# A change to a kernel

A Trainium2 kernel in Tile for eight cores. Each change is traced through the code before it is run; then its result is given, and at the end why.

## The inputs

From the reference program:

~~~python
kernel_name = 'mk_flamingo_gated_d1_seqx_r2_026acd'
~~~

The reference program's inputs, by name, type and shape, before any split over the cores:

~~~text
x: bfloat16 [2, 1024, 2048]
ctx_4096: bfloat16 [2, 2048, 2048]
g_xattn: bfloat16 [1]
g_ffn: bfloat16 [1]
L0_xattn_x1_scale: bfloat16 [1]
L0_xattn_x1_zp: bfloat16 [1]
L0_xattn_x2_scale: bfloat16 [1]
L0_xattn_x2_zp: bfloat16 [1]
L0_ffn_U: bfloat16 [2048, 512]
L0_ffn_S: bfloat16 [512]
L0_ffn_V: bfloat16 [2048, 512]
~~~

## The kernel

This version passes the check below.

~~~python
import concourse.bass as bass
import concourse.tile as tile
from concourse import mybir
from concourse.libnrt import get_dma_mask_from_physical, logical_to_physical_core_id
from concourse.masks import make_identity
F32 = mybir.dt.float32
BF16 = mybir.dt.bfloat16
F16 = mybir.dt.float16
ALU = mybir.AluOpType
ACT = mybir.ActivationFunctionType
ENG = mybir.EngineType
POOL = ENG.Pool
P = 128
D = 2048
TOK = 512
NT = TOK // P
KT = D // P
KH = KT // 2
C = 1024
NB = C // 512
CK = C // P
R = 512
RK = R // P
OFF = 1024.0
EPS = 1e-5
GROUPS = [list(range(8))]
def input_shard_spec():
    return {
        "x": ("core_a", ("core_b", "hbm"), None),
        "ctx_4096": ("core_a", None, "hbm"),
        "L0_ffn_U": ("hbm", ("core_a", "core_b")),
        "L0_ffn_V": ("hbm", None),
        "L0_ffn_S": (("core_a", "core_b"),),
    }
def kernel(tc, ins, outs):
    nc = tc.nc
    x, ctx = ins["x"], ins["ctx_4096"]
    U, S, V = ins["L0_ffn_U"], ins["L0_ffn_S"], ins["L0_ffn_V"]
    out = outs[0]
    with (
        tc.tile_pool(name="const", bufs=1) as cp,
        tc.tile_pool(name="big", bufs=1) as bp,
        tc.tile_pool(name="work", bufs=2) as wp,
        tc.tile_pool(name="small", bufs=2) as mp,
        tc.tile_pool(name="pmm", bufs=4, space=bass.MemoryType.PSUM) as pmm,
        tc.tile_pool(name="ptr", bufs=2, space=bass.MemoryType.PSUM) as ptr,
        tc.tile_pool(name="ph", bufs=1, space=bass.MemoryType.PSUM) as ph,
    ):
        xo = [bp.tile([P, D], BF16, name=f"xo{j}") for j in range(2)]
        xr = [bp.tile([P, 2 * C], BF16, name=f"xr{j}") for j in range(2)]
        q1T = [[bp.tile([P, 2 * KH * P], F16, name=f"q1T{j}_{f}") for f in range(2)] for j in range(2)]
        q2 = [bp.tile([P, C], F16, name=f"q2_{i}") for i in range(KT)]
        vt = bp.tile([P, CK, R], BF16, name="vt")
        cs = cp.tile([P, RK], F32, name="cs")
        rsum = [bp.tile([P, 2], F32, name=f"rsum{j}") for j in range(2)]
        part = [cp.tile([P, 2], F32, name=f"part{j}") for j in range(2)]
        cs_peer = bp.tile([P, RK], F32, name="cs_peer")
        ut = bp.tile([P, CK, P], BF16, name="ut")
        uT = bp.tile([P, RK * C], BF16, name="uT")
        recv = [bp.tile([P, 8, C], BF16, name=f"recv{t}") for t in range(NT)]
        peer = [bp.tile([P, R // 2 + 2], F32, name=f"peer{t}") for t in range(NT)]
        sc1 = cp.tile([P, 2], BF16, name="sc1")
        sc2 = cp.tile([P, 2], BF16, name="sc2")
        sc3 = cp.tile([P, 2], BF16, name="sc3")
        f1 = cp.tile([P, 4], F32, name="f1")
        f2 = cp.tile([P, 4], F32, name="f2")
        nz1 = cp.tile([P, 1], F32, name="nz1")
        th = cp.tile([P, 2], F32, name="th")
        coef = cp.tile([P, 2], F32, name="coef")
        sv = cp.tile([P, 1], BF16, name="sv")
        sg = cp.tile([P, 1], F32, name="sg")
        epst = cp.tile([P, 1], F32, name="epst")
        warm = cp.tile([P, 1], F32, name="warm")
        ident = cp.tile([P, P], F16, name="ident")
        identb = cp.tile([P, P], BF16, name="identb")
        onesb = cp.tile([P, P], BF16, name="onesb")
        dummy = cp.tile([P, 512], F16, name="dummy")
        ps, xbs, x1s, sums_, x1Ts, pays, hss = {}, {}, {}, {}, {}, {}, {}
        def stats(j):
            st = mp.tile([P, 4, 6], F32, name="st")
            for i in range(4):
                nc.vector.bn_stats(st[:, i, :], xo[j][:, i * 512:(i + 1) * 512])
            mv = mp.tile([P, 2], F32, name="mv")
            nc.vector.bn_aggr(mv[:], st[:])
            rs = mp.tile([P, 3], F32, name="rs")
            nc.scalar.activation(rs[:, 0:1], mv[:, 1:2], ACT.Sqrt, bias=epst[:])
            return mv, rs
        def chain(mv, rs):
            nc.vector.reciprocal(rs[:, 0:1], rs[:, 0:1])
            nc.vector.tensor_tensor(rs[:, 1:2], rs[:, 0:1], f1[:, 2:3], op=ALU.mult)
            nc.vector.scalar_tensor_tensor(rs[:, 2:3], in0=mv[:, 0:1], scalar=rs[:, 1:2], in1=f1[:, 3:4], op0=ALU.mult, op1=ALU.subtract)
        def affine(i, act):
            src = q2[i][:].bitcast(BF16)
            if act:
                nc.scalar.activation(q2[i][:], src, ACT.Identity, scale=f2[:, 2:3], bias=f2[:, 3:4])
            else:
                nc.vector.tensor_scalar(q2[i][:], src, f2[:, 2:3], f2[:, 3:4], op0=ALU.mult, op1=ALU.add)
        def clip(dst, src):
            nc.vector.tensor_scalar(dst, src, OFF, OFF + 255.0, op0=ALU.max, op1=ALU.min)
        def q1s(t, i):
            at = (t % 2) * C + (i % KH) * P
            return q1T[t // 2][i // KH][:, at:at + P]
        def mm(t, i, ns=range(NB)):
            if t not in ps:
                ps[t] = {}
            for n in ns:
                if i == 0:
                    ps[t][n] = pmm.tile([P, 512], F32, name="mm")
                nc.tensor.matmul(ps[t][n][:], lhsT=q1s(t, i), rhs=q2[i][:, n * 512:(n + 1) * 512], start=(i == 0), stop=(i == KT - 1))
        def xbias(t):
            bias = mp.tile([P, 1], F32, name="bias")
            nc.vector.tensor_tensor(bias[:], rsum[t // 2][:, t % 2:t % 2 + 1], coef[:, 1:2], op=ALU.mult)
            xbs[t] = wp.tile([P, C], F32, name="xb")
            nc.scalar.activation(xbs[t][:], xr[t // 2][:, (t % 2) * C:(t % 2 + 1) * C], ACT.Identity, bias=bias[:])
        def evac1(t, n):
            if n == 0:
                x1s[t] = wp.tile([P, C], BF16, name="x1", bufs=3)
                sums_[t] = mp.tile([P, 2 * NB], F32, name="sums", bufs=3)
            sl = slice(n * 512, (n + 1) * 512)
            nc.vector.scalar_tensor_tensor(x1s[t][:, sl], in0=ps[t][n][:], scalar=coef[:, 0:1], in1=xbs[t][:, sl], op0=ALU.mult, op1=ALU.add, accum_out=sums_[t][:, 2 * n:2 * n + 1])
        def tx1(t, n):
            if n == 0:
                x1Ts[t] = wp.tile([P, CK, P], BF16, name="x1T")
            pt = ptr.tile([P, 4, P], BF16, name="pt")
            for j in range(4):
                nc.tensor.transpose(pt[:, j, :], x1s[t][:, (n * 4 + j) * P:(n * 4 + j + 1) * P], identb[:])
            nc.scalar.copy(x1Ts[t][:, n * 4:(n + 1) * 4, :], pt[:])
        def squares(t, n):
            junk = wp.tile([P, 512], BF16, name="junk", bufs=1)
            nc.scalar.activation(junk[:], x1s[t][:, n * 512:(n + 1) * 512], ACT.Square, accum_out=sums_[t][:, 2 * n + 1:2 * n + 2])
        def keep_warm(n):
            wps = ptr.tile([P, 512], F32, name="pt")
            for _ in range(n):
                nc.tensor.matmul(wps[:], lhsT=dummy[:, 0:P], rhs=dummy[:], start=True, stop=True)
        hps = {}
        def ffn1_part(t, rr, kk, whole=True):
            b = 0 if whole else rr[0] // 2
            if (t, b) not in hps:
                hps[t, b] = ph.tile([P, RK, P], F32, name="hp" if b == 0 else "pr")
            for r in rr:
                for k in kk:
                    first = k == 0 and (whole or r == rr[0])
                    last = k == CK - 1 and (whole or r == rr[-1])
                    nc.tensor.matmul(hps[t, b][:, r, :], lhsT=vt[:, k, r * P:(r + 1) * P], rhs=x1Ts[t][:, k, :], start=first, stop=last)
        def pay_part(t, rr, whole=True):
            if t not in pays:
                pays[t] = wp.tile([P, R // 2 + 2], F32, name="pay", bufs=NT)
                nc.vector.tensor_tensor(pays[t][:, R // 2:], sums_[t][:, 0:2], sums_[t][:, 2:4], op=ALU.add)
            a, b = rr[0] * P // 2, (rr[-1] + 1) * P // 2
            return nc.scalar.copy(pays[t][:, a:b].bitcast(BF16), hps[t, 0 if whole else rr[0] // 2][:, rr[0]:rr[-1] + 1, :].rearrange("p a b -> p (a b)"))
        def ffn1(t):
            ffn1_part(t, range(RK), range(CK))
            pay_part(t, range(RK))
        with (
            tc.manual_schedule(engines={ENG.PE, ENG.DVE, ENG.Activation, ENG.SP, ENG.Pool}),
            tc.collective(
                replica_groups=GROUPS,
                shared_outs=[a[:] for a in recv + peer + q1T[0] + q1T[1] + xr + rsum + [uT, cs_peer]],
                sems=4 + 2 + 2 + (NT + 1) + (2 * NT + 1) + 1,
            ) as cc,
        ):
            *free_sems, done = cc.sems
            def places(arm):
                chip = arm.logical - arm.logical % 8
                return arm.logical % 8, [logical_to_physical_core_id(chip + i, arm.node_id_4) for i in range(8)]
            tally = []
            def settle(aps):
                for arm in tc.SwitchCoreId([POOL], n=256):
                    cc.wait_inc(done, sum(c.get(arm.logical % 8, 0) for c in tally), acquire_for_writing=aps, block_collective=True)
            def send(xors, fn, acquire):
                sem = free_sems.pop()
                total, count = None, {}
                tally.append(count)
                for arm in tc.SwitchCoreId([POOL], n=256):
                    r, phys = places(arm)
                    bits = 0
                    for dst, src in fn(r):
                        for xo_ in xors:
                            mask = get_dma_mask_from_physical(phys[r], phys[r ^ xo_])
                            cc.remote_dma(dst, src, remote_sem=sem, pid=phys[r ^ xo_] % 8, routing_id=arm.pa.rid, dma_engine_mask=mask, local_sem=done)
                            bits += mask.bit_count()
                    assert count.setdefault(r, bits) == bits
                    got = len(fn(r)) * sum(get_dma_mask_from_physical(phys[r ^ xo_], phys[r]).bit_count() for xo_ in xors)
                    assert total in (None, got)
                    total = got
                cc.wait_inc(sem, total, acquire=acquire)
            def gather(t, sl):
                sem = free_sems.pop()
                count = {}
                tally.append(count)
                for arm in tc.SwitchCoreId([POOL], n=256):
                    r, phys = places(arm)
                    masks = [get_dma_mask_from_physical(phys[i], phys[0]) for i in range(8)]
                    if r == 0:
                        cc.wait_inc(sem, sum(m.bit_count() for m in masks[1:]), acquire=[recv[t][:, 1:, sl]])
                    else:
                        cc.remote_dma(recv[t][:, r, sl], recv[t][:, 0, sl], remote_sem=sem, pid=phys[0] % 8, routing_id=arm.pa.rid, dma_engine_mask=masks[r], local_sem=done)
                        assert count.setdefault(r, masks[r].bit_count()) == masks[r].bit_count()
            def qpiece(j, p, rs):
                q = wp.tile([P, C], F16, name="q", bufs=4)
                nc.vector.tensor_scalar(q[:], xo[j][:, p * C:(p + 1) * C], rs[:, 1:2], rs[:, 2:3], op0=ALU.mult, op1=ALU.subtract)
                clip(q[:], q[:])
                return q
            def tpiece(j, p, q, split=False):
                pt = ptr.tile([P, C], F16, name="pt")
                for i in range(KH):
                    nc.tensor.transpose(pt[:, i * P:(i + 1) * P], q[:, i * P:(i + 1) * P], ident[:])
                if split:
                    nc.scalar.activation(q1T[j][p][:, bass.ds(slot_act, C // 2)], pt[:, 0:C // 2], ACT.Identity, bias=nz1[:])
                    nc.vector.tensor_scalar(q1T[j][p][:, bass.ds(mid_dve, C // 2)], pt[:, C // 2:], nz1[:], None, op0=ALU.add)
                else:
                    nc.scalar.activation(q1T[j][p][:, bass.ds(slot_act, C)], pt[:], ACT.Identity, bias=nz1[:])
            def spiece(j, p):
                def fn(r):
                    s = (r % 2) * C
                    return [(q1T[j][p][:, s:s + C],) * 2]
                send([1], fn, [q1T[j][p][:]])
            def clip2(i):
                clip(q2[i][:], q2[i][:])
            def qsum(j, p, q):
                junk = wp.tile([P, C], F16, name="qjunk", bufs=1)
                nc.vector.tensor_scalar(junk[:], q[:], f1[:, 3:4], None, op0=ALU.subtract, op1=ALU.add, accum_out=part[j][:, p:p + 1])
            def sres(j):
                def fn(r):
                    s, d = (1 - r % 2) * C, (r % 2) * C
                    return [(xr[j][:, d:d + C], xo[j][:, s:s + C]), (rsum[j][:, r % 2:r % 2 + 1],) * 2]
                nc.vector.tensor_copy(xr[j][:, bass.ds(h_dve, C)], xo[j][:, bass.ds(h_dve, C)])
                nc.vector.tensor_tensor(rsum[j][:, bass.ds(hs_dve, 1)], part[j][:, 0:1], part[j][:, 1:2], op=ALU.add)
                send([1], fn, [xr[j][:], rsum[j][:]])
            def pay_send(t, a, b):
                send([1], lambda r: [(peer[t][:, a:b], pays[t][:, a:b])], [peer[t][:, a:b]])
            def take(t, a, b):
                if t not in hss:
                    hss[t] = (wp.tile([P, R], BF16, name="hs"), mp.tile([P, 4], F32, name="tot"))
                nc.vector.tensor_tensor(hss[t][0][:, 2 * a:2 * b], pays[t][:, a:b].bitcast(BF16), peer[t][:, a:b].bitcast(BF16), op=ALU.add)
            def moments(t):
                tot = hss[t][1]
                nc.vector.tensor_tensor(tot[:, 0:2], pays[t][:, R // 2:], peer[t][:, R // 2:], op=ALU.add)
                nc.vector.tensor_scalar(tot[:, 0:2], tot[:, 0:2], 1.0 / D, None, op0=ALU.mult)
                nc.vector.tensor_tensor(tot[:, 2:3], tot[:, 0:1], tot[:, 0:1], op=ALU.mult)
                nc.vector.tensor_tensor(tot[:, 2:3], tot[:, 1:2], tot[:, 2:3], op=ALU.subtract)
                nc.scalar.activation(tot[:, 2:3], tot[:, 2:3], ACT.Sqrt, bias=epst[:])
                nc.vector.reciprocal(tot[:, 3:4], tot[:, 2:3])
            def receive(t):
                take(t, 0, R // 2)
                moments(t)
            o = out.rearrange("a (b s j p) (h c) -> j s p (a b) h c", b=2, s=2, j=2, p=P, h=2)
            pos = {}
            def ffn2_mm(t, lo, hi, rr):
                if (t, lo) not in pos:
                    pos[t, lo] = pmm.tile([P, 512], F32, name="mm")
                for r in rr:
                    nc.tensor.matmul(pos[t, lo][:, 0:hi - lo], lhsT=hss[t][0][:, r * P:(r + 1) * P], rhs=uT[:, r * C + lo:r * C + hi], start=(r == 0), stop=(r == RK - 1))
            def ffn2_out(t, lo, hi):
                sl = slice(lo, hi)
                nc.vector.scalar_tensor_tensor(recv[t][:, 0, sl], in0=pos[t, lo][:, 0:hi - lo], scalar=hss[t][1][:, 3:4], in1=x1s[t][:, sl], op0=ALU.mult, op1=ALU.add)
                gather(t, sl)
                for h in range(2):
                    nc.sync.dma_start(out=o[t // 2, t % 2, :, :, h, sl], in_=recv[t][:, h::2, sl], cond=is0)
            def ffn2(t, n):
                ffn2_mm(t, n * 512, (n + 1) * 512, range(RK))
                ffn2_out(t, n * 512, (n + 1) * 512)
            def load_x(j, n):
                w = D // n
                for i in range(n):
                    nc.sync.dma_start(out=xo[j][:, i * w:(i + 1) * w], in_=x[0, j * P:(j + 1) * P, i * w:(i + 1) * w])
            def load_c(i):
                nc.sync.dma_start(out=q2[i][:].bitcast(BF16), in_=ctx[0, i * P:(i + 1) * P, :])
            load_x(0, 4)
            def load_s(dst, names):
                for i, nm in enumerate(names):
                    nc.sync.dma_start(out=dst[:, i:i + 1], in_=ins[nm][:].partition_broadcast(P))
            load_s(sc1, ["L0_xattn_x1_scale", "L0_xattn_x1_zp"])
            load_c(0)
            load_s(sc2, ["L0_xattn_x2_scale", "L0_xattn_x2_zp"])
            nc.vector.memset(dummy[:], 0.0)
            nc.vector.memset(epst[:], EPS)
            nc.scalar.activation(warm[:], epst[:], ACT.Sqrt)
            for i in range(1, 8):
                load_c(i)
            pid_act = nc.scalar.partition_id()
            pid_dve = nc.vector.partition_id()
            slot_act = nc.scalar.snap((pid_act % 2) * C)
            h_dve = nc.vector.snap((pid_dve % 2) * C)
            mid_dve = nc.vector.snap((pid_dve % 2) * C + C // 2)
            hs_dve = nc.vector.snap(pid_dve % 2)
            make_identity(nc, ident[:])
            make_identity(nc, identb[:])
            nc.gpsimd.memset(onesb[:], 1.0)
            wps = ph.tile([P, 512], F32, name="hp")
            for _ in range(18):
                nc.tensor.matmul(wps[:], lhsT=dummy[:, 0:P], rhs=dummy[:], start=True, stop=True)
            mv, rs = stats(0)
            nc.vector.tensor_copy(f1[:, 0:2], sc1[:])
            nc.vector.reciprocal(f1[:, 2:3], f1[:, 0:1])
            nc.vector.tensor_scalar(f1[:, 3:4], f1[:, 1:2], OFF, None, op0=ALU.add)
            nc.vector.reciprocal(rs[:, 0:1], rs[:, 0:1])
            nc.vector.tensor_copy(f2[:, 0:2], sc2[:])
            nc.vector.tensor_tensor(rs[:, 1:2], rs[:, 0:1], f1[:, 2:3], op=ALU.mult)
            nc.vector.reciprocal(f2[:, 2:3], f2[:, 0:1])
            nc.vector.scalar_tensor_tensor(rs[:, 2:3], in0=mv[:, 0:1], scalar=rs[:, 1:2], in1=f1[:, 3:4], op0=ALU.mult, op1=ALU.subtract)
            nc.vector.tensor_scalar(f2[:, 3:4], f2[:, 1:2], OFF, None, op0=ALU.add)
            nc.vector.tensor_scalar(nz1[:], f1[:, 3:4], -1.0, None, op0=ALU.mult)
            affine(0, True)
            qa = qpiece(0, 0, rs)
            qb = qpiece(0, 1, rs)
            tpiece(0, 0, qa, True)
            spiece(0, 0)
            nc.vector.memset(q2[8][:, 0:1], 0.0)
            tpiece(0, 1, qb)
            spiece(0, 1)
            keep_warm(6)
            clip2(0)
            affine(1, False)
            clip2(1)
            for i in (2, 4, 6):
                affine(i + 1, True)
                affine(i, False)
                clip2(i)
                if i == 4:
                    qsum(0, 0, qa)
                clip2(i + 1)
            for i in range(8, 12):
                load_c(i)
            nc.sync.dma_start(out=vt[:], in_=V.rearrange("(k p) r -> p k r", p=P))
            load_c(12)
            load_c(13)
            load_x(1, 2)
            load_c(14)
            load_c(15)
            load_s(sc3, ["g_xattn", "g_ffn"])
            nc.sync.dma_start(out=ut[:], in_=U.rearrange("(p k) r -> p k r", p=P))
            nc.sync.dma_start(out=sv[:], in_=S.rearrange("(p o) -> p o", o=1))
            is0 = nc.sync.snap(nc.sync.partition_id() == 0)
            qsum(0, 1, qb)
            sres(0)
            affine(9, True)
            affine(8, False)
            clip2(8)
            affine(10, False)
            clip2(10)
            clip2(9)
            affine(11, True)
            clip2(11)
            blk_act = nc.scalar.snap((pid_act // 2) * C)
            nc.vector.tensor_tensor(coef[:, 0:1], f1[:, 0:1], f2[:, 0:1], op=ALU.mult)
            def both(a, b):
                for i in range(a, b):
                    mm(0, i)
                    mm(1, i)
            both(0, 9)
            pc = ph.tile([P, RK], F32, name="pr")
            for r in range(RK):
                for k in range(CK):
                    nc.tensor.matmul(pc[:, r:r + 1], lhsT=vt[:, k, r * P:(r + 1) * P], rhs=onesb[:, 0:1], start=(r == k == 0), stop=(r == RK - 1 and k == CK - 1))
            nc.scalar.copy(cs[:], pc[:])
            send([1], lambda r: [(cs_peer[:], cs[:])], [cs_peer[:]])
            affine(13, True)
            affine(12, False)
            clip2(12)
            clip2(13)
            both(9, 12)
            mv1, rs1 = stats(1)
            csum = cp.tile([P, RK], BF16, name="csum")
            nc.vector.tensor_tensor(csum[:], cs[:], cs_peer[:], op=ALU.add)
            chain(mv1, rs1)
            diag = cp.tile([P, RK, P], BF16, name="diag")
            nc.vector.tensor_tensor(diag[:], identb[:].unsqueeze(1).to_broadcast([P, RK, P]), csum[:].unsqueeze(2).to_broadcast([P, RK, P]), op=ALU.mult)
            qa = qpiece(1, 0, rs1)
            affine(15, True)
            affine(14, False)
            clip2(14)
            clip2(15)
            qb = qpiece(1, 1, rs1)
            both(12, 13)
            pb = ph.tile([P, R], F32, name="hp")
            nc.tensor.matmul(pb[:], lhsT=onesb[:], rhs=diag[:].rearrange("p a b -> p (a b)"), start=True, stop=True)
            cmr = cp.tile([P, R], BF16, name="cmr")
            nc.scalar.activation(cmr[:], pb[:], ACT.Copy, scale=1.0 / D)
            nc.scalar.activation(th[:], sc3[:], ACT.Tanh)
            nc.scalar.activation(warm[:], epst[:], ACT.Sqrt)
            both(13, 14)
            tpiece(1, 0, qa)
            spiece(1, 0)
            for i in range(14, 16):
                mm(0, i)
            tpiece(1, 1, qb)
            spiece(1, 1)
            for i in range(14, 16):
                mm(1, i)
            nc.vector.tensor_tensor(sg[:], sv[:], th[:, 1:2], op=ALU.mult)
            nc.vector.tensor_tensor(coef[:, 0:1], coef[:, 0:1], th[:, 0:1], op=ALU.mult)
            nc.vector.scalar_tensor_tensor(coef[:, 1:2], in0=coef[:, 0:1], scalar=-1.0, in1=f2[:, 3:4], op0=ALU.mult, op1=ALU.mult)
            xbias(0)
            xbias(1)
            def center(a, b):
                nc.vector.tensor_tensor(vt[:, a:b, :], vt[:, a:b, :], cmr[:].unsqueeze(1).to_broadcast([P, b - a, R]), op=ALU.subtract)
            def block(buf):
                def fn(r):
                    s = (r // 2) * C
                    return [(buf[:, s:s + C],) * 2]
                send([2, 4, 6], fn, [buf[:]])
            center(0, 4)
            pt = ptr.tile([P, CK * P], BF16, name="pt")
            for k in range(CK):
                nc.tensor.transpose(pt[:, k * P:(k + 1) * P], ut[:, k, :], identb[:])
            nc.scalar.activation(uT[:, bass.ds(blk_act, C)].rearrange("p (i k) -> p i k", k=CK), pt[:].rearrange("p (k i) -> p i k", k=CK), ACT.Copy, scale=sg[:])
            block(uT)
            def mms(t, a, b, ns=range(NB)):
                for i in range(a, b):
                    mm(t, i, ns)
            whole = (0, R // 2 + 2)
            evac1(0, 0)
            evac1(0, 1)
            center(4, 8)
            evac1(1, 0)
            evac1(1, 1)
            qsum(1, 0, qa)
            qsum(1, 1, qb)
            sres(1)
            mms(2, 0, 2)
            tx1(0, 0)
            tx1(0, 1)
            squares(0, 0)
            squares(0, 1)
            mms(2, 2, 4)
            ffn1(0)
            pay_send(0, *whole)
            xbias(2)
            mms(2, 4, 6)
            tx1(1, 0)
            tx1(1, 1)
            squares(1, 0)
            squares(1, 1)
            mms(2, 6, 8)
            receive(0)
            ffn1(1)
            pay_send(1, *whole)
            xbias(3)
            mms(2, 8, 10)
            ffn2(0, 0)
            ffn2(0, 1)
            receive(1)
            mms(2, 10, 16)
            evac1(2, 0)
            evac1(2, 1)
            ffn2(1, 0)
            ffn2(1, 1)
            mms(3, 0, 6, [0])
            tx1(2, 0)
            tx1(2, 1)
            squares(2, 0)
            squares(2, 1)
            mms(3, 6, 11, [0])
            ffn1(2)
            pay_send(2, *whole)
            mms(3, 11, 16, [0])
            evac1(3, 0)
            receive(2)
            mms(3, 0, 6, [1])
            tx1(3, 0)
            squares(3, 0)
            ffn2(2, 0)
            mms(3, 6, 12, [1])
            ffn2(2, 1)
            mms(3, 12, 16, [1])
            evac1(3, 1)
            ffn1_part(3, range(2), range(4), False)
            ffn1_part(3, range(2, RK), range(4), False)
            tx1(3, 1)
            keep_warm(1)
            ffn1_part(3, range(2), range(4, CK), False)
            squares(3, 1)
            pay_part(3, range(2), False)
            pay_send(3, 0, P)
            ffn1_part(3, range(2, RK), range(4, CK), False)
            pay_part(3, range(2, RK), False)
            pay_send(3, P, R // 2 + 2)
            keep_warm(9)
            take(3, 0, P)
            take(3, P, R // 2)
            moments(3)
            pieces = [(0, 256), (256, 512), (512, 1024)]
            for lo, hi in pieces:
                ffn2_mm(3, lo, hi, range(2))
            for lo, hi in pieces:
                ffn2_mm(3, lo, hi, range(2, RK))
                ffn2_out(3, lo, hi)
            settle([a[:] for a in q1T[0] + q1T[1] + xo + rsum + [uT, cs] + recv] + [pays[t][:] for t in range(NT)])
~~~

## The check

Each version is built for the chip and then run in the instruction-level simulator with its race detector on. The run must end, and the outputs must be finite and agree with the reference within bounds. A version can fail by a data race, a semaphore race, a deadlock, NaN or inf, wrong values, a read of memory that it has not written, or a refusal by the build. The simulator fills memory that was never written with NaN and refuses most reads of bytes that still belong to an earlier tile. Tile gives a tile its slot at its first write; tiles of one tag take their slots in the order in which the code first writes them, while other ready work may be reordered; a deadlock over slots is found when the kernel is built.

## Change 1, to the kernel above

~~~diff
--- before.py
+++ after.py
@@ -16,6 +16,7 @@
 NT = TOK // P
 KT = D // P
 KH = KT // 2
+KQ = KT // 4
 C = 1024
 NB = C // 512
 CK = C // P
@@ -48,7 +49,7 @@
     ):
         xo = [bp.tile([P, D], BF16, name=f"xo{j}") for j in range(2)]
         xr = [bp.tile([P, 2 * C], BF16, name=f"xr{j}") for j in range(2)]
-        q1T = [[bp.tile([P, 2 * KH * P], F16, name=f"q1T{j}_{f}") for f in range(2)] for j in range(2)]
+        q1T = [[bp.tile([P, 2 * KQ * P], F16, name=f"q1T{j}_{f}") for f in range(4)] for j in range(2)]
         q2 = [bp.tile([P, C], F16, name=f"q2_{i}") for i in range(KT)]
         vt = bp.tile([P, CK, R], BF16, name="vt")
         cs = cp.tile([P, RK], F32, name="cs")
@@ -98,8 +99,8 @@
         def clip(dst, src):
             nc.vector.tensor_scalar(dst, src, OFF, OFF + 255.0, op0=ALU.max, op1=ALU.min)
         def q1s(t, i):
-            at = (t % 2) * C + (i % KH) * P
-            return q1T[t // 2][i // KH][:, at:at + P]
+            at = (t % 2) * KQ * P + (i % KQ) * P
+            return q1T[t // 2][i // KQ][:, at:at + P]
         def mm(t, i, ns=range(NB)):
             if t not in ps:
                 ps[t] = {}
@@ -145,18 +146,18 @@
         def pay_part(t, rr, whole=True):
             if t not in pays:
                 pays[t] = wp.tile([P, R // 2 + 2], F32, name="pay", bufs=NT)
-                nc.vector.tensor_tensor(pays[t][:, R // 2:], sums_[t][:, 0:2], sums_[t][:, 2:4], op=ALU.add)
-            a, b = rr[0] * P // 2, (rr[-1] + 1) * P // 2
+                nc.vector.tensor_tensor(pays[t][:, 0:2], sums_[t][:, 0:2], sums_[t][:, 2:4], op=ALU.add)
+            a, b = 2 + rr[0] * P // 2, 2 + (rr[-1] + 1) * P // 2
             return nc.scalar.copy(pays[t][:, a:b].bitcast(BF16), hps[t, 0 if whole else rr[0] // 2][:, rr[0]:rr[-1] + 1, :].rearrange("p a b -> p (a b)"))
         def ffn1(t):
             ffn1_part(t, range(RK), range(CK))
-            pay_part(t, range(RK))
+            return pay_part(t, range(RK))
         with (
             tc.manual_schedule(engines={ENG.PE, ENG.DVE, ENG.Activation, ENG.SP, ENG.Pool}),
             tc.collective(
                 replica_groups=GROUPS,
                 shared_outs=[a[:] for a in recv + peer + q1T[0] + q1T[1] + xr + rsum + [uT, cs_peer]],
-                sems=4 + 2 + 2 + (NT + 1) + (2 * NT + 1) + 1,
+                sems=6 + 2 + 2 + (NT + 1) + (2 * NT + 1) + 1,
             ) as cc,
         ):
             *free_sems, done = cc.sems
@@ -196,25 +197,28 @@
                     else:
                         cc.remote_dma(recv[t][:, r, sl], recv[t][:, 0, sl], remote_sem=sem, pid=phys[0] % 8, routing_id=arm.pa.rid, dma_engine_mask=masks[r], local_sem=done)
                         assert count.setdefault(r, masks[r].bit_count()) == masks[r].bit_count()
-            def qpiece(j, p, rs):
+            def qaffine(j, p, rs):
                 q = wp.tile([P, C], F16, name="q", bufs=4)
                 nc.vector.tensor_scalar(q[:], xo[j][:, p * C:(p + 1) * C], rs[:, 1:2], rs[:, 2:3], op0=ALU.mult, op1=ALU.subtract)
+                return q
+            def qpiece(j, p, rs):
+                q = qaffine(j, p, rs)
                 clip(q[:], q[:])
                 return q
             def tpiece(j, p, q, split=False):
                 pt = ptr.tile([P, C], F16, name="pt")
                 for i in range(KH):
                     nc.tensor.transpose(pt[:, i * P:(i + 1) * P], q[:, i * P:(i + 1) * P], ident[:])
+                nc.scalar.activation(q1T[j][2 * p][:, bass.ds(slot_act, 512)], pt[:, 0:512], ACT.Identity, bias=nz1[:])
                 if split:
-                    nc.scalar.activation(q1T[j][p][:, bass.ds(slot_act, C // 2)], pt[:, 0:C // 2], ACT.Identity, bias=nz1[:])
-                    nc.vector.tensor_scalar(q1T[j][p][:, bass.ds(mid_dve, C // 2)], pt[:, C // 2:], nz1[:], None, op0=ALU.add)
+                    nc.vector.tensor_scalar(q1T[j][2 * p + 1][:, bass.ds(slot_dve, 512)], pt[:, 512:], nz1[:], None, op0=ALU.add)
                 else:
-                    nc.scalar.activation(q1T[j][p][:, bass.ds(slot_act, C)], pt[:], ACT.Identity, bias=nz1[:])
-            def spiece(j, p):
+                    nc.scalar.activation(q1T[j][2 * p + 1][:, bass.ds(slot_act, 512)], pt[:, 512:], ACT.Identity, bias=nz1[:])
+            def spiece(j, *quarters):
                 def fn(r):
-                    s = (r % 2) * C
-                    return [(q1T[j][p][:, s:s + C],) * 2]
-                send([1], fn, [q1T[j][p][:]])
+                    s = (r % 2) * 512
+                    return [(q1T[j][f][:, s:s + 512],) * 2 for f in quarters]
+                send([1], fn, [q1T[j][f][:] for f in quarters])
             def clip2(i):
                 clip(q2[i][:], q2[i][:])
             def qsum(j, p, q):
@@ -232,10 +236,10 @@
             def take(t, a, b):
                 if t not in hss:
                     hss[t] = (wp.tile([P, R], BF16, name="hs"), mp.tile([P, 4], F32, name="tot"))
-                nc.vector.tensor_tensor(hss[t][0][:, 2 * a:2 * b], pays[t][:, a:b].bitcast(BF16), peer[t][:, a:b].bitcast(BF16), op=ALU.add)
+                nc.vector.tensor_tensor(hss[t][0][:, 2 * a:2 * b], pays[t][:, 2 + a:2 + b].bitcast(BF16), peer[t][:, 2 + a:2 + b].bitcast(BF16), op=ALU.add)
             def moments(t):
                 tot = hss[t][1]
-                nc.vector.tensor_tensor(tot[:, 0:2], pays[t][:, R // 2:], peer[t][:, R // 2:], op=ALU.add)
+                nc.vector.tensor_tensor(tot[:, 0:2], pays[t][:, 0:2], peer[t][:, 0:2], op=ALU.add)
                 nc.vector.tensor_scalar(tot[:, 0:2], tot[:, 0:2], 1.0 / D, None, op0=ALU.mult)
                 nc.vector.tensor_tensor(tot[:, 2:3], tot[:, 0:1], tot[:, 0:1], op=ALU.mult)
                 nc.vector.tensor_tensor(tot[:, 2:3], tot[:, 1:2], tot[:, 2:3], op=ALU.subtract)
@@ -255,8 +259,12 @@
                 sl = slice(lo, hi)
                 nc.vector.scalar_tensor_tensor(recv[t][:, 0, sl], in0=pos[t, lo][:, 0:hi - lo], scalar=hss[t][1][:, 3:4], in1=x1s[t][:, sl], op0=ALU.mult, op1=ALU.add)
                 gather(t, sl)
+            def store(t, lo, hi, after=None):
+                sl = slice(lo, hi)
                 for h in range(2):
-                    nc.sync.dma_start(out=o[t // 2, t % 2, :, :, h, sl], in_=recv[t][:, h::2, sl], cond=is0)
+                    st = nc.sync.dma_start(out=o[t // 2, t % 2, :, :, h, sl], in_=recv[t][:, h::2, sl], cond=is0)
+                    if after is not None:
+                        tc.add_manual_dep(st.ins, after.ins.name, mybir.DependencyInfo(mybir.DependencyClass.Sync, mybir.DependencyReason.DATA), reason="the exchange comes first on the DMA engines")
             def ffn2(t, n):
                 ffn2_mm(t, n * 512, (n + 1) * 512, range(RK))
                 ffn2_out(t, n * 512, (n + 1) * 512)
@@ -276,13 +284,14 @@
             nc.vector.memset(dummy[:], 0.0)
             nc.vector.memset(epst[:], EPS)
             nc.scalar.activation(warm[:], epst[:], ACT.Sqrt)
-            for i in range(1, 8):
+            for i in range(1, 7):
                 load_c(i)
+            load_s(sc3, ["g_xattn", "g_ffn"])
             pid_act = nc.scalar.partition_id()
             pid_dve = nc.vector.partition_id()
-            slot_act = nc.scalar.snap((pid_act % 2) * C)
+            slot_act = nc.scalar.snap((pid_act % 2) * 512)
             h_dve = nc.vector.snap((pid_dve % 2) * C)
-            mid_dve = nc.vector.snap((pid_dve % 2) * C + C // 2)
+            slot_dve = nc.vector.snap((pid_dve % 2) * 512)
             hs_dve = nc.vector.snap(pid_dve % 2)
             make_identity(nc, ident[:])
             make_identity(nc, identb[:])
@@ -303,13 +312,26 @@
             nc.vector.tensor_scalar(nz1[:], f1[:, 3:4], -1.0, None, op0=ALU.mult)
             affine(0, True)
             qa = qpiece(0, 0, rs)
-            qb = qpiece(0, 1, rs)
+            qb = qaffine(0, 1, rs)
             tpiece(0, 0, qa, True)
             spiece(0, 0)
-            nc.vector.memset(q2[8][:, 0:1], 0.0)
+            spiece(0, 1)
+            nc.vector.memset(q2[7][:, 0:1], 0.0)
+            for i in range(7, 12):
+                load_c(i)
+            load_x(1, 2)
+            load_c(12)
+            load_c(13)
+            nc.sync.dma_start(out=vt[:], in_=V.rearrange("(k p) r -> p k r", p=P))
+            load_c(14)
+            load_c(15)
+            nc.sync.dma_start(out=sv[:], in_=S.rearrange("(p o) -> p o", o=1))
+            nc.sync.dma_start(out=ut[:], in_=U.rearrange("(p k) r -> p k r", p=P))
+            is0 = nc.sync.snap(nc.sync.partition_id() == 0)
+            clip(qb[:], qb[:])
             tpiece(0, 1, qb)
-            spiece(0, 1)
-            keep_warm(6)
+            spiece(0, 2, 3)
+            keep_warm(5)
             clip2(0)
             affine(1, False)
             clip2(1)
@@ -320,18 +342,8 @@
                 if i == 4:
                     qsum(0, 0, qa)
                 clip2(i + 1)
-            for i in range(8, 12):
-                load_c(i)
-            nc.sync.dma_start(out=vt[:], in_=V.rearrange("(k p) r -> p k r", p=P))
-            load_c(12)
-            load_c(13)
-            load_x(1, 2)
-            load_c(14)
-            load_c(15)
-            load_s(sc3, ["g_xattn", "g_ffn"])
-            nc.sync.dma_start(out=ut[:], in_=U.rearrange("(p k) r -> p k r", p=P))
-            nc.sync.dma_start(out=sv[:], in_=S.rearrange("(p o) -> p o", o=1))
-            is0 = nc.sync.snap(nc.sync.partition_id() == 0)
+            nc.scalar.activation(th[:], sc3[:], ACT.Tanh)
+            nc.scalar.activation(warm[:], epst[:], ACT.Sqrt)
             qsum(0, 1, qb)
             sres(0)
             affine(9, True)
@@ -341,66 +353,62 @@
             clip2(10)
             clip2(9)
             affine(11, True)
+            nc.vector.tensor_tensor(coef[:, 0:1], f1[:, 0:1], f2[:, 0:1], op=ALU.mult)
+            nc.vector.tensor_tensor(coef[:, 0:1], coef[:, 0:1], th[:, 0:1], op=ALU.mult)
+            nc.vector.scalar_tensor_tensor(coef[:, 1:2], in0=coef[:, 0:1], scalar=-1.0, in1=f2[:, 3:4], op0=ALU.mult, op1=ALU.mult)
             clip2(11)
+            mv1, rs1 = stats(1)
+            xbias(0)
+            xbias(1)
+            chain(mv1, rs1)
+            qa = qpiece(1, 0, rs1)
+            affine(12, False)
+            clip2(12)
+            affine(13, True)
+            qb = qpiece(1, 1, rs1)
+            clip2(13)
             blk_act = nc.scalar.snap((pid_act // 2) * C)
-            nc.vector.tensor_tensor(coef[:, 0:1], f1[:, 0:1], f2[:, 0:1], op=ALU.mult)
             def both(a, b):
                 for i in range(a, b):
                     mm(0, i)
                     mm(1, i)
-            both(0, 9)
+            both(0, 12)
+            tpiece(1, 0, qa)
+            spiece(1, 0, 1)
             pc = ph.tile([P, RK], F32, name="pr")
             for r in range(RK):
                 for k in range(CK):
                     nc.tensor.matmul(pc[:, r:r + 1], lhsT=vt[:, k, r * P:(r + 1) * P], rhs=onesb[:, 0:1], start=(r == k == 0), stop=(r == RK - 1 and k == CK - 1))
-            nc.scalar.copy(cs[:], pc[:])
+            nc.vector.tensor_copy(cs[:], pc[:])
             send([1], lambda r: [(cs_peer[:], cs[:])], [cs_peer[:]])
-            affine(13, True)
-            affine(12, False)
-            clip2(12)
-            clip2(13)
-            both(9, 12)
-            mv1, rs1 = stats(1)
+            affine(14, False)
+            clip2(14)
+            affine(15, False)
+            clip2(15)
+            for i in range(12, 16):
+                mm(0, i)
+            tpiece(1, 1, qb)
+            spiece(1, 2, 3)
             csum = cp.tile([P, RK], BF16, name="csum")
             nc.vector.tensor_tensor(csum[:], cs[:], cs_peer[:], op=ALU.add)
-            chain(mv1, rs1)
             diag = cp.tile([P, RK, P], BF16, name="diag")
             nc.vector.tensor_tensor(diag[:], identb[:].unsqueeze(1).to_broadcast([P, RK, P]), csum[:].unsqueeze(2).to_broadcast([P, RK, P]), op=ALU.mult)
-            qa = qpiece(1, 0, rs1)
-            affine(15, True)
-            affine(14, False)
-            clip2(14)
-            clip2(15)
-            qb = qpiece(1, 1, rs1)
-            both(12, 13)
+            nc.vector.tensor_tensor(sg[:], sv[:], th[:, 1:2], op=ALU.mult)
+            for i in range(12, 14):
+                mm(1, i)
             pb = ph.tile([P, R], F32, name="hp")
             nc.tensor.matmul(pb[:], lhsT=onesb[:], rhs=diag[:].rearrange("p a b -> p (a b)"), start=True, stop=True)
             cmr = cp.tile([P, R], BF16, name="cmr")
             nc.scalar.activation(cmr[:], pb[:], ACT.Copy, scale=1.0 / D)
-            nc.scalar.activation(th[:], sc3[:], ACT.Tanh)
-            nc.scalar.activation(warm[:], epst[:], ACT.Sqrt)
-            both(13, 14)
-            tpiece(1, 0, qa)
-            spiece(1, 0)
-            for i in range(14, 16):
-                mm(0, i)
-            tpiece(1, 1, qb)
-            spiece(1, 1)
             for i in range(14, 16):
                 mm(1, i)
-            nc.vector.tensor_tensor(sg[:], sv[:], th[:, 1:2], op=ALU.mult)
-            nc.vector.tensor_tensor(coef[:, 0:1], coef[:, 0:1], th[:, 0:1], op=ALU.mult)
-            nc.vector.scalar_tensor_tensor(coef[:, 1:2], in0=coef[:, 0:1], scalar=-1.0, in1=f2[:, 3:4], op0=ALU.mult, op1=ALU.mult)
-            xbias(0)
-            xbias(1)
             def center(a, b):
-                nc.vector.tensor_tensor(vt[:, a:b, :], vt[:, a:b, :], cmr[:].unsqueeze(1).to_broadcast([P, b - a, R]), op=ALU.subtract)
+                nc.vector.tensor_tensor(vt[:, :, a:b], vt[:, :, a:b], cmr[:, a:b].unsqueeze(1).to_broadcast([P, CK, b - a]), op=ALU.subtract)
             def block(buf):
                 def fn(r):
                     s = (r // 2) * C
                     return [(buf[:, s:s + C],) * 2]
                 send([2, 4, 6], fn, [buf[:]])
-            center(0, 4)
             pt = ptr.tile([P, CK * P], BF16, name="pt")
             for k in range(CK):
                 nc.tensor.transpose(pt[:, k * P:(k + 1) * P], ut[:, k, :], identb[:])
@@ -412,9 +420,10 @@
             whole = (0, R // 2 + 2)
             evac1(0, 0)
             evac1(0, 1)
-            center(4, 8)
+            center(0, R // 2)
             evac1(1, 0)
             evac1(1, 1)
+            center(R // 2, R)
             qsum(1, 0, qa)
             qsum(1, 1, qb)
             sres(1)
@@ -439,12 +448,15 @@
             xbias(3)
             mms(2, 8, 10)
             ffn2(0, 0)
+            store(0, 0, 512)
             ffn2(0, 1)
+            store(0, 512, C)
             receive(1)
             mms(2, 10, 16)
             evac1(2, 0)
             evac1(2, 1)
             ffn2(1, 0)
+            store(1, 0, 512)
             ffn2(1, 1)
             mms(3, 0, 6, [0])
             tx1(2, 0)
@@ -452,18 +464,20 @@
             squares(2, 0)
             squares(2, 1)
             mms(3, 6, 11, [0])
-            ffn1(2)
+            g = ffn1(2)
             pay_send(2, *whole)
+            store(1, 512, C, g)
             mms(3, 11, 16, [0])
             evac1(3, 0)
             receive(2)
-            mms(3, 0, 6, [1])
+            mms(3, 0, 8, [1])
             tx1(3, 0)
             squares(3, 0)
             ffn2(2, 0)
-            mms(3, 6, 12, [1])
+            store(2, 0, 512)
+            mms(3, 8, 13, [1])
             ffn2(2, 1)
-            mms(3, 12, 16, [1])
+            mms(3, 13, 16, [1])
             evac1(3, 1)
             ffn1_part(3, range(2), range(4), False)
             ffn1_part(3, range(2, RK), range(4), False)
@@ -472,18 +486,20 @@
             ffn1_part(3, range(2), range(4, CK), False)
             squares(3, 1)
             pay_part(3, range(2), False)
-            pay_send(3, 0, P)
+            pay_send(3, 0, P + 2)
             ffn1_part(3, range(2, RK), range(4, CK), False)
-            pay_part(3, range(2, RK), False)
-            pay_send(3, P, R // 2 + 2)
-            keep_warm(9)
+            g = pay_part(3, range(2, RK), False)
+            pay_send(3, P + 2, R // 2 + 2)
+            store(2, 512, C, g)
+            keep_warm(7)
             take(3, 0, P)
+            moments(3)
             take(3, P, R // 2)
-            moments(3)
             pieces = [(0, 256), (256, 512), (512, 1024)]
             for lo, hi in pieces:
                 ffn2_mm(3, lo, hi, range(2))
             for lo, hi in pieces:
                 ffn2_mm(3, lo, hi, range(2, RK))
                 ffn2_out(3, lo, hi)
+                store(3, lo, hi)
             settle([a[:] for a in q1T[0] + q1T[1] + xo + rsum + [uT, cs] + recv] + [pays[t][:] for t in range(NT)])
~~~

### Trace

1. The diff in order.
- `KQ = 4`; `q1T` becomes 2x4 tiles of 1024 F16; `q1s` is reindexed.
- `pays`/`peer`: sums move to words 0:2, payload to 2:258; `ffn1` returns the copy.
- `sems=4+...` becomes `6+...`.
- `qaffine` is split from `qpiece`; `tpiece` writes quarters; `spiece` takes several quarters.
- `take` and `moments` follow the new layout.
- `store` is split from `ffn2_out`, with an optional manual dependency.
- Loads of `q2[7..15]`, `vt`, `xo[1]`, `sv`, `ut`, `sc3` move; the gate memset goes from `q2[8]` to `q2[7]`.
- `slot_act` has stride 512; `slot_dve` replaces `mid_dve`.
- Tanh, `coef`, `xbias(0/1)`, `stats(1)` and the `q` pieces of j=1 move earlier; `cs` is copied by DVE.
- `center` slices columns instead of k.
- Stores are placed by hand; `pay_send(3,...)` splits at P+2; `moments(3)` precedes the second `take`.

2. Quarter indices. `tpiece(j,p)` puts i=0..3 of its half into `q1T[j][2p]` and 4..7 into `q1T[j][2p+1]`, at `(pid%2)*512`. The reader takes `q1T[t//2][i//KQ]` at `(t%2)*512+(i%4)*128`. For i=0, quarter 0 offset 0; i=7, quarter 1 offset 384; i=15, quarter 3 offset 384 or, with t odd, 896, ending at 1024. Space is 8 x 2 KiB against 4 x 4 KiB, unchanged.

3. Exchange of quarters. Core r sends `s = (r % 2) * 512`, its own slot, to the same columns of core r^1, so each core holds both slots afterwards. Does every quarter get sent? For j=0: (0), (1), (2,3); for j=1: (0,1), (2,3). All eight are covered. The first call sends quarter 0 (Act), the second quarter 1 (DVE); both are written by `tpiece(0,0,qa,True)` before.

4. Semaphores. `send` and `gather` pop one each: spiece 5, sres 2, cs 1, block 1, pay 5 (t=0,1,2 one each, t=3 two), gathers 2+2+2+3 = 9. The sum is 23. The constant is 6+2+2+5+9+1 = 25, of which one is `done`, leaving 24. One is never popped; nothing waits on it, so no wait can go short. With two quarters, `got = len(fn(r)) * ...` counts both copies and `bits` accumulates over both, so the remote wait and `settle` agree with the increments. Each exchange has its own semaphore.

5. `q2[7]` gate. Does the memset spoil loaded data? `load_c` now runs 1..6 first; the memset of `q2[7][:, 0:1]` comes next, then `load_c(7)` overwrites the full tile. `affine(7, True)` is in the loop at i=6, later. All of 7..15 are loaded once. SP stalls until DVE reaches the memset; DVE before it needs `xo[0]`, `sc1`, `sc2`, PE transposes and the Act copy, whose loads all precede the stall on SP. No cycle.

6. Late clip. `qb = qaffine(0, 1, rs)` is raw until `clip(qb[:], qb[:])`, which stands before `tpiece(0, 1, qb)` and `qsum(0, 1, qb)`. Tag `q` has four slots for four tiles, so no reuse.

7. Names read early. `th` is written by the Tanh after the affine loop, from `sc3`, loaded before the gate. `coef` follows with th, f1, f2 all written. `coef[:, 0:1]` is multiplied by th once only, since the old block is removed. `xbias(0/1)` read `rsum[0]`, `xr[0]`, acquired by `sres(0)` earlier. `sg` uses `sv` and `th[:, 1:2]` before the `uT` activation.

8. Queue cycles. DVE's bias for `xbias(0)` waits for Pool's `sres(0)`, behind the three spieces; the peers need only DVE, PE and Act work placed earlier. PE `both(0, 12)` needs q2[0..11], all clipped before. PE then does `tpiece(1,0)` with qa written, Pool sends quarters 0,1, PE does `pc`, DVE copies `cs` from PSUM, Pool sends it. DVE affines 14 and 15 follow, PE `mm(0, 12..15)` uses them, then `tpiece(1,1)`. DVE `csum` waits for the cs exchange, `diag` feeds `pb`, Act gives `cmr`. Each edge points to earlier text.

9. PSUM slots. pmm holds mm(0) and mm(1), four tiles; mm(2) starts after `evac1(0/1)`. `hp` goes warm, pb, hps; `pr` goes pc, then t=3. `ptr` tiles are consumed by copies in the same call. In the split `tpiece` Act and DVE read one bank; Tile keeps same-bank accesses of two engines within one tile ordered. Banks: 4+2+2 = 8.

10. `center`. `vt[:, :, a:b]` is [P,8,256]; `cmr[:, a:b].unsqueeze(1).to_broadcast([P, CK, 256])` matches. Calls (0,256) and (256,512) cover R. `pc` reads vt uncentered, earlier in text; `ffn1(0)` comes after both halves. Operands are SBUF, from partition 0.

11. Pay layout. `a = 2 + rr[0]*64`: for r 0..1 words 2:130, for 2..3 words 130:258; bitcast gives 256 BF16 each, and the whole is 512. `pay_send(3, 0, 130)` carries sums and the first half; `(130, 258)` the rest; `whole` is (0,258). `take(3,0,128)` reads 2:130, `take(3,128,256)` reads 130:258. Does `moments(3)` read peer words before arrival? It reads 0:2, in the first send, acquired. `tot` exists from the first `take`.

12. Stores. Pieces: t=0,1,2 as (0,512),(512,1024), t=3 three pieces; each follows its `ffn2_out`, hence its gather's acquire. `store(1,512,C,g)` waits on Act's copy for t=2; that copy needs PE and `x1T`, nothing from SP's stores. `store(2,512,C,g)` waits on the t=3 copy, likewise. Even with the edge read the other way, the store needs only a gather earlier on Pool, so no cycle is formed. `recv` slots are never reused, so a delayed store loses nothing.

13. `add_manual_dep` takes an instruction, a name and a DependencyInfo, as used; class `Sync` instead of `NoSync` is not printed elsewhere, a small unknown. `nc.scalar.copy` was already returned by `pay_part`.

14. Weighing. No wait lacks its increment, every moved read has its writer before it, and the layouts agree on both sides. The riskiest new access is `moments(3)` before the second half arrives, closed by `pay_send(3, 0, P + 2)`. The forecast is a pass, with the manual dependency as the remaining doubt.

Verdict before the run: it passes the check (chance of passing: 82 in 100).

### Result

The version passed the check.

## Why change 1 passed

A near version read memory that it had not written, or went out of bounds:

~~~text
concourse.bass_interp.WorkerFailure: Worker process crashed during simulation: 1 (exit code 1), 2 (exit code 1), 3 (exit code 1), 4 (exit code 1), 5 (exit code 1), 6 (exit code 1), 7 (exit code 1), 8 (exit code 1)
Worker 1 raised RuntimeError: Attempt to read data for sbuf tensor q2_7_134 (id: 25) accessed memory that's partially uninitialized
(The other workers' errors are in this exception's `raised`, and on stderr.)
~~~

From that version to this one:

~~~diff
--- before.py
+++ after.py
@@ -318,4 +318,15 @@
             spiece(0, 1)
             nc.vector.memset(q2[7][:, 0:1], 0.0)
+            for i in range(7, 12):
+                load_c(i)
+            load_x(1, 2)
+            load_c(12)
+            load_c(13)
+            nc.sync.dma_start(out=vt[:], in_=V.rearrange("(k p) r -> p k r", p=P))
+            load_c(14)
+            load_c(15)
+            nc.sync.dma_start(out=sv[:], in_=S.rearrange("(p o) -> p o", o=1))
+            nc.sync.dma_start(out=ut[:], in_=U.rearrange("(p k) r -> p k r", p=P))
+            is0 = nc.sync.snap(nc.sync.partition_id() == 0)
             clip(qb[:], qb[:])
             tpiece(0, 1, qb)
@@ -332,15 +343,4 @@
                     qsum(0, 0, qa)
                 clip2(i + 1)
-            for i in range(7, 12):
-                load_c(i)
-            load_x(1, 2)
-            load_c(12)
-            load_c(13)
-            nc.sync.dma_start(out=vt[:], in_=V.rearrange("(k p) r -> p k r", p=P))
-            load_c(14)
-            load_c(15)
-            nc.sync.dma_start(out=sv[:], in_=S.rearrange("(p o) -> p o", o=1))
-            nc.sync.dma_start(out=ut[:], in_=U.rearrange("(p k) r -> p k r", p=P))
-            is0 = nc.sync.snap(nc.sync.partition_id() == 0)
             nc.scalar.activation(th[:], sc3[:], ACT.Tanh)
             nc.scalar.activation(warm[:], epst[:], ACT.Sqrt)
~~~

The riskiest place is `q2[7]`. Change 1 shortens the first load loop to `range(1, 7)`, so tile 7 is no longer loaded there, and `nc.vector.memset(q2[7][:, 0:1], 0.0)` writes one column of it. The affine loop reads tile 7 at `affine(i + 1, True)` with i = 6, through `src = q2[i][:].bitcast(BF16)`, all 1024 columns.

What keeps it right is `for i in range(7, 12): load_c(i)` standing directly after the memset, ahead of that loop. Dependencies follow the order in which the code is written: the DMA waits for the memset, and the affine waits for the DMA.

The near version has the same load block after the loop. Its message, "sbuf tensor q2_7_134 ... partially uninitialized", fits exactly: one column written by the memset, the rest not yet. The message names the tensor but not the reader; it must be `affine(7, True)`, the first read of the tile in the text, since that call then writes the whole tile. The other tiles in the moved block, 8 to 15, are first read after the loop in both versions.

The deciding rule, that a read such as `affine(7, True)` needs all the columns it reads written earlier in program order, comes from the code and the message. In the kernel before the change, `range(1, 8)` loaded tile 7 before the loop and the gate was on `q2[8]`, loaded before `affine(8, False)`.

On a chip. No chip run of this version is shown, and a pass in the simulator leaves that open.

The trace in hindsight. The forecast was right. Step 5 decided it: the full load of `q2[7]` precedes `affine(7, True)`. Two loose sentences elsewhere, both harmless. Step 8, "DVE's bias for `xbias(0)` waits for Pool's `sres(0)`, behind the three spieces", does not say whose Pool: the `cc.wait_inc` in `send` holds no engine by itself, and the bias waits for the count that the partner core's `sres(0)` raises, and that send stands behind the partner's three spieces. Step 9, "`ptr` tiles are consumed by copies in the same call", is not true of `keep_warm`: nothing reads its `wps`, and its slot is free once its matmuls are done. The counts in step 4 recount: 23 popped of 24. The result settles the doubt in step 13 over class `Sync`, as far as building and simulating go; which way the edge runs stays unshown.

To carry over. When a load loop is shortened and its tail moves behind a small gating memset, check that the full load still stands in the text before the first read of each tile, since the memset writes only its own column.
